# A change to a kernel

A Trainium2 kernel in Tile. Each change is traced through the code before it is run; then its result is given, and at the end why.

## The inputs

The reference program's inputs, by name, type and shape:

~~~text
x: float32 [32, 128, 64, 64]
L0_conv_kernels: float32 [4, 128, 128, 3, 3]
L0_conv_fc_w: float32 [4, 128]
L0_conv_fc_b: float32 [4]
L1_attn_w_down: float32 [16, 128]
L1_attn_b_down: float32 [16]
L1_attn_in_proj_w: float32 [48, 16]
L1_attn_in_proj_b: float32 [48]
L1_attn_out_proj_w: float32 [16, 16]
L1_attn_out_proj_b: float32 [16]
L1_attn_w_up: float32 [128, 16]
L1_attn_b_up: float32 [128]
L1_attn_gate: float32 [1]
L1_attn_ln_gamma: float32 [128]
L1_attn_ln_beta: float32 [128]
L1_ffn_W: float32 [128, 128]
L1_ffn_V: float32 [128, 128]
L1_ffn_gamma: float32 [128]
L1_ffn_beta: float32 [128]
~~~

## The kernel

This version passes the check below. Parts that the changes do not touch are left out, as marked.

~~~python
from contextlib import ExitStack
import concourse.bass as bass
import concourse.tile as tile
from concourse import mybir
from concourse.masks import make_identity
from concourse._compat import with_exitstack
F32 = mybir.dt.float32
AF = mybir.ActivationFunctionType
ALU = mybir.AluOpType
AX = mybir.AxisListType
P = 128
EPS = 1e-5
H = W = 64
T = H * W
BLK = 512
NBLK = T // BLK
NK = 4
NH = 4
HD = 4
DK = NH * HD
WIN = 144
HALF = WIN // 2
NWG = 7
GT = NWG * WIN
GH = GT // 2
CH = 128
SUB = 16
NR = 20
# ... lines 29 to 60 left out
):
    nc = tc.nc
    NB = x.shape[0]
# ... lines 64 to 66 left out
    ctx.enter_context(nc.allow_non_contiguous_dma(reason="small weights laid out once"))
    const = ctx.enter_context(tc.tile_pool(name="const", bufs=1))
    dram = ctx.enter_context(tc.tile_pool(name="dram", bufs=1, space=bass.MemoryType.DRAM))
    x2_d = dram.tile([NB, P, T], F32, name="x2_d")
    z_d = dram.tile([NB, P, T], F32, name="z_d")
# ... lines 72 to 108 left out
    fWT = const.tile([P, P], F32, name="fWT")
    nc.sync.dma_start(fWT, ffn_WT)
    fVT = const.tile([P, P], F32, name="fVT")
# ... lines 112 to 114 left out
    bdr = const.tile([P, DK], F32, name="bdr")
    nc.sync.dma_start(bdr, b_down.partition_broadcast(P))
    ipr = const.tile([P, 3 * DK], F32, name="ipr")
    nc.sync.dma_start(ipr, in_proj_b.partition_broadcast(P))
    ipT = const.tile([DK, 3 * DK], F32, name="ipT")
    nc.sync.dma_start(ipT, in_projT)
    okf = const.tile([P, 1], F32, name="okf")
    oki = const.tile([P, 1], mybir.dt.int32, name="oki")
    with tc.tile_pool(name="sb1", bufs=1) as sb1, tc.tile_pool(
        name="ps1", bufs=1, space=bass.MemoryType.PSUM
    ) as ps1:
# ... lines 126 to 136 left out
        nc.vector.tensor_reduce(xmax, xm, axis=AX.X, op=ALU.max)
# ... lines 138 to 142 left out
        nc.vector.scalar_tensor_tensor(qk, r_ps, xmax, ipr, ALU.mult, ALU.add)
        pr_ = sb1.tile([P, NH, HD], F32, name="pr_")
# ... lines 145 to 147 left out
        sm = sb1.tile([P, NH], F32, name="sm")
        nc.vector.tensor_reduce(sm, pr_, axis=AX.X, op=ALU.add)
        smx = sb1.tile([P, 1], F32, name="smx")
        nc.vector.tensor_reduce(smx, sm, axis=AX.X, op=ALU.max)
        nc.vector.tensor_scalar(okf, smx, 60.0 / HD**-0.5, None, ALU.is_le)
        nc.vector.tensor_copy(oki, okf)
    okv = const.tile([P, 1], mybir.dt.int32, name="okv")
    with tc.tile_pool(name="sb2", bufs=1) as sb2, tc.tile_pool(
        name="ps2", bufs=1, space=bass.MemoryType.PSUM
    ) as ps2:
# ... lines 158 to 162 left out
        nc.vector.tensor_reduce(vr, va_, axis=AX.X, op=ALU.add)
        vt_ = ps2.tile([P, P], F32, name="vt_")
        nc.tensor.transpose(vt_, vr.to_broadcast([P, P]), ident)
        vm = sb2.tile([P, 1], F32, name="vm")
        nc.vector.tensor_reduce(vm, vt_, axis=AX.X, op=ALU.max)
# ... lines 168 to 174 stand in the diff
            keep = pa.enter_context(tc.tile_pool(name="keep", bufs=1))
            big = pa.enter_context(tc.tile_pool(name="big", bufs=2))
            one = pa.enter_context(tc.tile_pool(name="one", bufs=1))
            two = pa.enter_context(tc.tile_pool(name="two", bufs=2))
            sml = pa.enter_context(tc.tile_pool(name="sml", bufs=2))
            p_sc = pa.enter_context(tc.tile_pool(name="p_sc", bufs=1, space=bass.MemoryType.PSUM))
            p_nm = pa.enter_context(tc.tile_pool(name="p_nm", bufs=2, space=bass.MemoryType.PSUM))
            p_1 = pa.enter_context(tc.tile_pool(name="p_1", bufs=1, space=bass.MemoryType.PSUM))
            def sc_tile():
                return p_sc.tile([P, 4, BLK], F32, name="sc")
            def nm_tile():
                return p_nm.tile([P, BLK], F32, name="nm")
            def kept(shape, name, fill=None):
                t = keep.tile(shape, F32, name=name)
                if fill is not None:
# ... lines 190 to 192 left out
            for i, n in enumerate(("wqB", "wkB", "wvB")):
                t = kept([P, P], n, 0.0)
                for g in range(NQ):
                    r = slice(16 * g, 16 * g + 16)
                    nc.sync.dma_start(t[r, r], in_projT[:, i * DK : (i + 1) * DK])
                wqkv.append(t)
# ... lines 199 to 202 left out
            for g in range(NQ):
                r = slice(16 * g, 16 * g + 16)
# ... lines 205 to 210 left out
            mqk = kept([P, 2 * NH], "mqk")
            nc.vector.tensor_reduce(
                mqk, memb.rearrange("p (q g) -> p g q", q=4), axis=AX.X, op=ALU.add
            )
            m16 = kept([P, 8], "m16")
            nc.vector.tensor_reduce(
                m16, ident.rearrange("p (g k) -> p g k", k=16), axis=AX.X, op=ALU.add
            )
            mvt = kept([P, 2, 2, 2, NH, HD], "mvt")
            for q1 in range(2):
                for u in range(2):
                    nc.vector.tensor_copy(
                        mvt[:, q1, :, u],
                        m16.rearrange("p (b h o) -> p b h o", b=2, o=1).to_broadcast([P, 2, NH, HD]),
                    )
            VEf = kept([P, NWG * NQ * NH * NR + 32 - NR], "VE", 0.0)
            VE = VEf[:, 0 : NWG * NQ * NH * NR].rearrange("p (w h o) -> p w h o", h=NH, o=NR)
            VTf = kept([P, NWG * NQ * NR + 32 - NR], "VT", 0.0)
            VT = VTf[:, 0 : NWG * NQ * NR].rearrange("p (w o) -> p w o", o=NR)
            for h in range(NH):
# ... lines 231 to 248 left out
            nc.vector.tensor_reduce(aw[:, DK:NR], bv, axis=AX.X, op=ALU.add)
# ... lines 250 to 255 left out
            wps = nm_tile()
            wmn = kept([P, 1], "wmn")
            for q in range(4):
                r = slice(32 * q, 32 * q + NR)
                nc.tensor.matmul(wps[r, 0:P], aw, wuT, start=True, stop=True)
                nc.vector.tensor_reduce(wmn[r], wps[r, 0:P], axis=AX.X, op=ALU.add)
                nc.vector.tensor_scalar_mul(wmn[r], wmn[r], 1.0 / P)
                nc.vector.tensor_scalar(
                    wc[r], wps[r, 0:P], wmn[r], ghalf[r], ALU.subtract, ALU.mult
                )
            gbp = nm_tile()
# ... lines 267 to 273 left out
            nc.vector.tensor_reduce(
                r4,
                ident.rearrange("p (q r) -> p r q", q=4)[:, 0:2],
                axis=AX.X,
                op=ALU.add,
# ... lines 279 to 283 left out
            s4 = kept([P, NH], "s4")
            nc.vector.tensor_reduce(
                s4,
                ident.rearrange("p (q r) -> p r q", q=4)[:, NR : NR + NH],
                axis=AX.X,
                op=ALU.add,
            )
            nc.vector.tensor_copy(
                spr[:, 0:DK].rearrange("p (h f) -> p h f", f=HD),
                s4.rearrange("p (h o) -> p h o", o=1).to_broadcast([P, NH, HD]),
            )
            nc.vector.tensor_copy(spr[:, DK:NR], s4)
            gx = kept([P, H + 2, W + 2], "gx", 0.0)
            base = [HALF * (q // 2) + 2 * GT * (q % 2) for q in range(4)]
            nc.scalar.preload_act_table_set("natural_log_exp_and_others")
            def inv_dev(dst, var, t, pool):
                l = pool.tile([P, t], F32, name=f"rl{t}")
                nc.scalar.activation(l, var, AF.Ln, bias=eps)
                y = pool.tile([P, t], F32, name=f"ry{t}")
                nc.scalar.activation(y, l, AF.Exp, scale=-0.5)
                nc.vector.tensor_mul(l, y, y)
# ... lines 305 to 312 stand in the diff
                        nc.tensor.matmul(
                            var[32 * c : 32 * c + 32, 0:UNIT],
                            avg[:, 32 - r : 64 - r],
                            sq[:, s],
                            start=(r == 0),
                            stop=(r == 1),
# ... lines 319 to 324 stand in the diff
                        nc.tensor.matmul(
                            ps[:, c, UNIT * r : UNIT * (r + 1)],
                            row[32 * c : 32 * c + 32, r],
                            rs[32 * c : 32 * c + 32],
                            start=True,
# ... lines 330 to 343 stand in the diff
                    nc.tensor.matmul(ps, cen, src[:, s], start=True, stop=True)
                    nc.scalar.activation(
# ... lines 346 to 382 stand in the diff
                nc.vector.tensor_add(co, lg_ps[:, 0:NK], fcb)
                nc.scalar.activation(co, co, AF.Exp, scale=-1.0)
                nc.vector.tensor_scalar(co, co, 1e30, 1.0, ALU.min, ALU.add)
                nc.vector.reciprocal(co, co)
                nc.scalar.activation(co, co, AF.Exp)
                cs = sml.tile([P, 1], F32, name="cs")
                nc.vector.tensor_reduce(cs, co, axis=AX.X, op=ALU.add)
                nc.vector.reciprocal(cs, cs)
                nc.vector.tensor_scalar(co, co, cs, gr, ALU.mult, ALU.mult)
                wb = one.tile([P, 9, P], F32, name="wb")
                nc.vector.tensor_scalar_mul(wb, kT[:, 0], co[:, 0:1])
                for k in range(1, NK):
# ... lines 395 to 403 stand in the diff
                    for t in range(9):
                        di, dj = t // 3, t % 3
                        nc.tensor.matmul(
                            ps,
                            wb[:, t, :],
                            gx[:, 8 * i + di : 8 * i + di + 8, dj : dj + W],
# ... lines 410 to 416 stand in the diff
                        gm,
                        gx[:, 1 + 8 * i : 9 + 8 * i, 1 : W + 1],
# ... lines 419 to 434 stand in the diff
                    for q in range(4):
                        o = base[q] + k * GH
                        nc.tensor.matmul(
                            ps[32 * q : 32 * q + 32, k, 0:GH],
                            wd,
                            zt[:, o : o + GH],
                            start=True,
                            stop=True,
                        )
# ... lines 444 to 450 stand in the diff
                    xb.rearrange("p (u m j) -> p m u j", u=2, j=16),
                )
                gf = gt[:, 0].rearrange("p m d -> p (m d)")
                qs = one.tile([P, GT], F32, name="qs")
                ks = one.tile([P, GT], F32, name="ks")
                ps = sc_tile()
                for i, wt in enumerate((wqB, wkB)):
                    for c in range(2):
                        n = 32 - c
                        nc.tensor.matmul(
                            ps[:, 2 * i + c, 0 : 16 * n],
                            wt,
                            gf[:, BLK * c : BLK * c + 16 * n],
# ... lines 464 to 467 left out
                nc.scalar.activation(
                    qs.rearrange("p (m d r) -> p m d r", m=NWG, r=9),
                    pf[:, 0:GT].rearrange("p (m r d) -> p m d r", m=NWG, r=9),
                    AF.Identity,
# ... lines 472 to 479 stand in the diff
                        [P, NWG, 8, DK]
                    ),
                )
                kt = one.tile([P, 2, NWG, NH, 16], F32, name="kt")
                for u in range(2):
                    for h in range(NH):
                        nc.gpsimd.tensor_scalar_mul(
                            kt[:, u, :, h, :],
                            ks.rearrange("p (m t) -> p m t", t=WIN)[:, :, P:WIN],
                            mqk[:, NH * u + h : NH * u + h + 1],
                        )
                ps = sc_tile()
                for m in range(NWG):
                    nc.tensor.matmul(
                        ps[:, m // 4, P * (m % 4) : P * (m % 4 + 1)],
                        gf[:, WIN * m : WIN * m + P],
# ... lines 496 to 499 left out
                for m in range(NWG):
                    nc.tensor.matmul(
                        ps[:, 2 + m // 4, P * (m % 4) : P * (m % 4 + 1)],
                        gtt[:, m].rearrange("p g k -> p (g k)"),
# ... lines 504 to 508 left out
                nc.scalar.copy(
                    VEv,
                    pf[:, 0 : NWG * P].rearrange("p (w h f) -> p w h f", h=NH, f=HD),
                )
                nc.vector.tensor_mul(
                    VT.rearrange("p (m g) o -> p m g o", g=NQ)[:, :, :, 0:DK],
                    pf[:, 2 * BLK : 2 * BLK + NWG * P].rearrange("p (m g o) -> p m g o", g=NQ, o=DK),
                    mvt.rearrange("p a b u h f -> p (a b u) (h f)")
# ... lines 517 to 529 stand in the diff
                            nc.tensor.matmul(
                                ap[32 * q : 32 * q + 32, o],
                                VEf[:, v : v + 32],
                                ex[:, q, h, :],
                                start=(hp == 0 and h == 0),
                                stop=(hp == 1 and h == 1),
                            )
                    if hp == 0:
                        for q in range(4):
                            v = NR * (NQ * m + 2 * q + u)
                            nc.tensor.matmul(
                                ap[32 * q : 32 * q + 32, o],
                                VTf[:, v : v + 32],
                                ext[:, q // 2, :],
# ... lines 544 to 554 stand in the diff
                    qe = two.tile([P, NH, WIN], F32, name="qe")
                    for h in range(NH):
                        nc.gpsimd.tensor_scalar_mul(
                            qe[:, h, :], qs[:, o : o + WIN], mqk[:, NH * u + h : NH * u + h + 1]
                        )
                    for hp in range(2):
                        ps = sc_tile()
                        for q in range(4):
                            r = slice(32 * q, 32 * q + 32)
                            nc.tensor.matmul(
                                ps[:, q, 0 : 2 * WIN],
                                ks[r, o : o + P],
                                qe[r, 2 * hp : 2 * hp + 2, :],
# ... lines 568 to 570 left out
                        if hp == 0:
                            for q in range(4):
                                r = slice(32 * q, 32 * q + 32)
                                t = 64 * (q % 2)
                                nc.tensor.matmul(
                                    ps[t : t + 64, q, 2 * WIN : 3 * WIN],
                                    kt[r, u, m],
                                    qs[r, o : o + WIN],
                                    start=True,
                                    stop=True,
# ... lines 581 to 587 stand in the diff
                            ex.rearrange("p q h t -> p q (h t)"),
                            ps[:, :, 0 : 2 * WIN],
                            AF.Exp,
                            scale=HD**-0.5,
                        )
                        if hp == 0:
                            ext = one.tile([P, 2, WIN], F32, name="ext")
                            for i in range(2):
                                nc.scalar.activation(
                                    ext[64 * i : 64 * i + 64],
                                    ps[64 * i : 64 * i + 64, i::2, 2 * WIN : 3 * WIN],
                                    AF.Exp,
# ... lines 600 to 640 stand in the diff
                        r = slice(32 * q, 32 * q + NR)
                        nc.tensor.matmul(ps[:, q, 0:GH], wc[r], av[r, c], start=True, stop=True)
                    zs = zt[:, 0 : 4 * GT].rearrange("p (a t) -> p a t", a=2)[:, :, c]
                    nc.vector.scalar_tensor_tensor(
                        zs, ps[:, 0:2, 0:GH], gbc, zs, ALU.add, ALU.add
                    )
                    zs = zt[:, HALF : HALF + 4 * GT].rearrange("p (a t) -> p a t", a=2)[:, :, c]
                    if k < 3:
                        nc.vector.tensor_add(zs, zs, ps[:, 2:4, 0:GH])
                    else:
# ... lines 651 to 723 stand in the diff
            NG5 = NH * (HD + 1)
            avg = keep.tile([P, 2 * P], F32, name="avg")
            nc.vector.memset(avg, 0.0)
            nc.vector.memset(avg[:, P : P + 1], 1.0 / P)
            row = keep.tile([P, NBLK, P], F32, name="row")
            nc.vector.tensor_copy(
                row, ident[:, 0:NBLK].rearrange("p (i o) -> p i o", o=1).to_broadcast([P, NBLK, P])
# ... lines 731 to 745 left out
            for q in range(4):
# ... lines 747 to 749 left out
                for u in range(2):
                    r = slice(32 * q + 16 * u, 32 * q + 16 * u + 16)
# ... lines 752 to 758 left out
            nc.vector.tensor_reduce(
                five,
                ident.rearrange("p (h f) -> p h f", f=32)[:, :, HD],
                axis=AX.X,
                op=ALU.add,
            )
            nc.vector.tensor_add(bk, bk, five)
            aw = keep.tile([DK, NH, HD + 1], F32, name="aw")
            nc.sync.dma_start(aw[:, :, 0:HD], out_proj_w.rearrange("e (h f) -> e h f", f=HD))
            bv = keep.tile([DK, NH, HD], F32, name="bv")
# ... lines 769 to 772 left out
            nc.vector.tensor_reduce(aw[:, :, HD], bv, axis=AX.X, op=ALU.add)
# ... lines 774 to 779 left out
            with tc.tile_pool(name="ps0", bufs=1, space=bass.MemoryType.PSUM) as ps0:
# ... lines 781 to 785 left out
            big = pa.enter_context(tc.tile_pool(name="big", bufs=2))
            one = pa.enter_context(tc.tile_pool(name="one", bufs=1))
            wrk = pa.enter_context(tc.tile_pool(name="wrk", bufs=2))
            sml = pa.enter_context(tc.tile_pool(name="sml", bufs=3))
# ... lines 790 to 792 left out
            gx = keep.tile([P, H + 2, W + 2], F32, name="gx")
# ... lines 794 to 797 left out
            for i in range(2):
                va = keep.tile([HALF, 2 * NWG, NH, 32], F32, name=f"va{i}")
# ... lines 800 to 806 left out
                return p_av.tile([P, BLK], F32, name="av")
            def norm(src, dst):
                var = av_tile()
                for i in range(NBLK):
# ... lines 811 to 813 left out
                    sq = wrk.tile([P, BLK], F32, name="sq")
# ... lines 815 to 819 left out
                rs = wrk.tile([P, BLK], F32, name="rs")
# ... lines 821 to 823 left out
            def spread(rs, i):
                ps = mm_tile()
                nc.tensor.matmul(ps, row[:, i, :], rs, start=True, stop=True)
                return ps
            def front(b):
                xt = big.tile([P, T], F32, name="xt")
# ... lines 830 to 832 left out
                st = sml.tile([P, NBLK, 6], F32, name="st")
# ... lines 834 to 839 left out
                gm = sml.tile([P, 1], F32, name="gm")
# ... lines 841 to 870 left out
                wb = one.tile([P, 9, P], F32, name="wb")
# ... lines 872 to 889 left out
                zt = big.tile([P, T + 8], F32, name="zt")
                nc.gpsimd.memset(zt[:, T:], 0.0)
                rs = norm(xt, zt)
# ... lines 893 to 897 left out
            def attention(zt):
                base = [HALF * (q // 2) + 2 * GT * (q % 2) for q in range(4)]
                xb = one.tile([P, 2 * GT], F32, name="xb")
# ... lines 901 to 920 left out
                for g in range(8):
# ... lines 922 to 926 left out
                    qs = wrk.tile([P, GT], F32, name="qs")
                    ks = wrk.tile([P, 2, GH], F32, name="ks")
                    for wt in (wq, wk):
# ... lines 930 to 934 left out
                        if wt is wq:
                            for c in range(2):
                                nc.scalar.activation(
# ... lines 938 to 940 left out
                                    bias=bq,
# ... lines 942 to 944 left out
                    va = vas[g % 2]
# ... lines 946 to 960 left out
                    for m in range(nw):
                        o = m * WIN
                        for pr in range(2):
# ... lines 964 to 974 left out
                            nc.vector.tensor_reduce(
# ... lines 976 to 979 left out
                                axis=AX.X,
# ... lines 981 to 994 left out
                    av = wrk.tile([P, GT], F32, name="avs")
                    for m0 in range(0, nw, 3):
                        ms = range(m0, min(m0 + 3, nw))
                        ap = av_tile()
                        for m in ms:
                            o = m * WIN
                            for pr in range(2):
# ... lines 1002 to 1012 left out
                                ex = sml.tile([HALF, 2, 2 * WIN], F32, name="ex")
# ... lines 1014 to 1016 left out
                                for j in range(2):
                                    h = 2 * pr + j
                                    for c in range(2):
                                        nc.tensor.matmul(
                                            ap[32 * h : 32 * h + 32, (m - m0) * WIN : (m - m0 + 1) * WIN],
                                            va[:, 2 * m + c, h, :],
                                            ex[:, j, c * WIN : (c + 1) * WIN],
# ... lines 1024 to 1026 left out
                        n = len(ms) * WIN
                        nc.scalar.copy(av[:, m0 * WIN : m0 * WIN + n], ap[:, 0:n])
                    n = nt // 8
                    ps = sc_tile()
                    tp = ps.rearrange("p a b -> p (a b)").rearrange("p (i h f) -> p i h f", h=NH, f=32)
                    for i in range(8):
                        nc.tensor.transpose(
                            tp[:n, i].rearrange("p h f -> p (h f)"), av[:, i * n : (i + 1) * n], ident
                        )
                    rd = sml.tile([P, 8, NH, 1], F32, name="rd")
                    nc.vector.reciprocal(rd[:n], tp[:n, :, :, HD : HD + 1])
                    on = sml.tile([P, 8, NH, HD + 1], F32, name="on")
                    nc.vector.tensor_mul(
                        on[:n], tp[:n, :, :, 0 : HD + 1], rd[:n].to_broadcast([n, 8, NH, HD + 1])
# ... lines 1041 to 1048 left out
                    oc = one.tile([NG5, GT], F32, name="oc")
                    nc.scalar.copy(
                        oc[:, 0:nt].rearrange("p (a b) -> p a b", a=2), ps[:NG5, :, 0 : 4 * n]
                    )
                    if t0 == 0:
                        nc.vector.tensor_scalar_mul(oc[:, 0:HALF], oc[:, 0:HALF], 2.0)
                    if t0 == 3 * GT:
                        nc.vector.tensor_scalar_mul(oc[:, GT - HALF : GT], oc[:, GT - HALF : GT], 2.0)
                    for i in range(2):
# ... lines 1058 to 1065 left out
                        s = slice(t0 + 4 * n * i, t0 + 4 * n * (i + 1))
                        if q < 2:
                            nc.vector.scalar_tensor_tensor(
                                zt[:, s], ps[:, 0 : 4 * n], gb, zt[:, s], ALU.add, ALU.add
# ... lines 1070 to 1072 left out
                nc.vector.tensor_scalar_add(zt[:, 4 * GT : T], zt[:, 4 * GT : T], gb)
            def tail(b, xt, zt):
                rs = norm(zt, zt)
                for i in range(NBLK):
                    s = slice(i * BLK, (i + 1) * BLK)
                    ps = spread(rs, i)
                    nc.vector.scalar_tensor_tensor(zt[:, s], zt[:, s], gam, ps, ALU.mult, ALU.mult)
# ... lines 1080 to 1093 stand in the diff
                nxt = front(b + 1) if b + 1 < NB else None
                attention(cur[1])
                tail(b, *cur)
                cur = nxt
    with tc.If(small > 0) as arm:
        images()
    with arm.Else():
        images_by_shift()
# ... lines 1102 to 1108 stand in the diff
    nc.vector.tensor_mul(shf, bmv[:, 0:1], scl)
    nc.vector.tensor_sub(shf, fb, shf)
    def by_runs():
        with ExitStack() as pb:
            zp = pb.enter_context(tc.tile_pool(name="zp", bufs=NSTR + 1))
            xp = pb.enter_context(tc.tile_pool(name="xp", bufs=2))
            hp = pb.enter_context(tc.tile_pool(name="hp", bufs=2))
            kp = pb.enter_context(tc.tile_pool(name="kp", bufs=1))
            p_v = pb.enter_context(tc.tile_pool(name="p_v", bufs=2, space=bass.MemoryType.PSUM))
            NG = NB // NI
            zs = {}
            def load(g):
                if g < NG:
                    zs[g] = zp.tile([P, NI, NRUN, RUN], F32, name="zr")
                    for i in range(NI):
                        nc.sync.dma_start(
                            zs[g][:, i].rearrange("p c r -> p (c r)"), z_d[g * NI + i]
                        )
            for g in range(NSTR + 1):
                load(g)
            def stream(j):
                yw = []
                for i in range(2):
                    y = kp.tile([P, NI, NRUN], F32, name=f"yw{j}_{i}")
                    nc.vector.memset(y, 0.0)
                    yw.append(y)
                for g in range(j, NG, NSTR):
                    zt = zs[g]
                    for r in range(RUN - WARM, RUN):
                        y, z = yw[r % 2][:, :, 1:], zt[:, :, 0 : NRUN - 1, r]
                        if r == RUN - WARM:
                            nc.scalar.activation(y, z, AF.Sigmoid, bias=shf, scale=scl)
                        else:
                            h = hp.tile([P, NI, NRUN], F32, name=f"h{j}")
# ... lines 1143 to 1146 left out
                            nc.vector.scalar_tensor_tensor(
                                h[:, :, 1:], z, scl, ps[:, :, 1:], ALU.mult, ALU.add
                            )
                            nc.scalar.activation(y, h[:, :, 1:], AF.Sigmoid, bias=shf)
                        yield
                    prev = yw[(RUN - 1) % 2]
                    for r in range(RUN):
                        h = hp.tile([P, NI, NRUN], F32, name=f"h{j}")
                        ps = p_v.tile([P, NI, NRUN], F32, name=f"v{j}")
                        nc.tensor.matmul(ps, fVT, prev, start=True, stop=True)
                        nc.vector.scalar_tensor_tensor(
                            h, zt[:, :, :, r], scl, ps, ALU.mult, ALU.add
                        )
                        prev = zt[:, :, :, r]
                        nc.scalar.activation(prev, h, AF.Sigmoid, bias=shf)
                        yield
# ... lines 1163 to 1169 left out
            step = 0
# ... lines 1171 to 1178 left out
    def by_steps():
        with ExitStack() as pb:
# ... lines 1181 to 1187 left out
            def load(k):
                s = slice(k * CH, (k + 1) * CH)
                zk = io.tile([P, NB, CH], F32, name="zk")
                nc.sync.dma_start(zk, z_d[:, :, s].rearrange("b c t -> c b t"))
                xk = io.tile([P, NB, CH], F32, name="xk")
                nc.sync.dma_start(xk, x2_d[:, :, s].rearrange("b c t -> c b t"))
                return zk, xk
# ... lines 1195 to 1230 left out
def kernel(**inputs):
# ... lines 1232 to 1261 left out
    for name, v in given.items():
        v = _np.ascontiguousarray(v)
        arrays[f"in_{name}_dram"] = v
        args.append(
            nc.dram_tensor(
# ... lines 1267 to 1269 left out
    for i, (shape, dtype) in enumerate(_OUTS):
        dt = _mybir.dt.from_np(_np.dtype(dtype))
        args.append(nc.dram_tensor(f"out_{i}_dram", shape, dt, kind="ExternalOutput").ap())
# ... lines 1273 to 1276 left out
~~~

## The check

Each version is built for the chip and then run in the instruction-level simulator with its race detector on. The run must end, and the outputs must be finite and agree with the reference within bounds. A version can fail by a data race, a semaphore race, a deadlock, NaN or inf, wrong values, a read of memory that it has not written, or a refusal by the build. The simulator fills memory that was never written with NaN and refuses most reads of bytes that still belong to an earlier tile. Tile gives a tile its slot at its first write; tiles of one tag take their slots in the order in which the code first writes them, while other ready work may be reordered; a deadlock over slots is found when the kernel is built.

## Change 1, to the kernel above

~~~diff
--- before.py
+++ after.py
@@ -168,7 +168,7 @@
         nc.vector.tensor_scalar(vm, vm, 1.2, None, ALU.is_le)
         nc.vector.tensor_copy(okv, vm)
     contr = nc.values_load(okv[0:1, 0:1], min_val=0, max_val=1)
-    bnst = const.tile([P, NB * NBLK, 6], F32, name="bnst")
+    bnmv = const.tile([P, NB, 2], F32, name="bnmv")
     small = nc.values_load(oki[0:1, 0:1], min_val=0, max_val=1)
     def images():
         with ExitStack() as pa:
@@ -305,8 +305,8 @@
                 nc.vector.scalar_tensor_tensor(l, var, EPS, l, ALU.add, ALU.mult)
                 nc.vector.tensor_scalar(l, l, -0.5, 1.5, ALU.mult, ALU.add)
                 nc.vector.tensor_mul(dst, y, l)
-            def spread_dev(sq, tag):
-                var = p_1.tile([P, BLK], F32, name=tag)
+            def deviations(sq):
+                var = p_1.tile([P, BLK], F32, name="va")
                 for r in range(2):
                     for c in range(4):
                         s = slice(BLK * c + UNIT * r, BLK * c + UNIT * (r + 1))
@@ -319,6 +319,8 @@
                         )
                 rs = two.tile([P, UNIT], F32, name="rs")
                 inv_dev(rs, var[:, 0:UNIT], UNIT, one)
+                return rs
+            def spread(rs):
                 ps = sc_tile()
                 for r in range(2):
                     for c in range(4):
@@ -330,14 +332,10 @@
                             stop=True,
                         )
                 return ps.rearrange("p c t -> p (c t)")
-            def squares(late):
-                if not late:
-                    return one.tile([P, 4 * BLK], F32, name="sq")
-                return one.tile([P, 2, 4, 2, WIN], F32, name="ex")
-            def flat(t):
-                return t if len(t.shape) == 2 else t.rearrange("p a q h t -> p (a q h t)")[:, 0 : 4 * BLK]
-            def centre(src, dst, h, late):
-                sq = flat(squares(late))
+            def part(h):
+                return slice(4 * BLK * h, 4 * BLK * (h + 1))
+            def centre(src, dst, h, tag):
+                sq = one.tile([P, 4 * BLK], F32, name=tag)
                 for i in range(4 * h, 4 * h + 4):
                     s = slice(i * BLK, (i + 1) * BLK)
                     ps = nm_tile()
@@ -346,37 +344,43 @@
                         sq[:, (i - 4 * h) * BLK : (i - 4 * h + 1) * BLK], ps, AF.Square
                     )
                     nc.vector.tensor_copy(dst[:, s], ps)
-                    yield 1
+                    yield 0.86, 0.8 if i % 4 < 3 else 1.2
                 return sq
             def load(b):
+                while b and ("conv", b - 1) not in done:
+                    yield
                 for i in range(4):
                     nc.sync.dma_start(
                         gx[:, 1 + 16 * i : 17 + 16 * i, 1 : W + 1], x[b, :, 16 * i : 16 * i + 16, :]
                     )
+                yield 0, 12
                 st = sml.tile([P, NBLK, 6], F32, name="st")
                 for i in range(NBLK):
                     nc.vector.bn_stats(st[:, i, :], gx[:, 1 + 8 * i : 9 + 8 * i, 1 : W + 1])
                 mv = sml.tile([P, 2], F32, name="mv")
                 nc.vector.bn_aggr(mv, st.rearrange("p i s -> p (i s)"))
+                yield 0, 6
                 gm_ps = nm_tile()
                 nc.tensor.matmul(gm_ps[:, 0:1], grp, mv[:, 0:1], start=True, stop=True)
                 gm = sml.tile([P, 1], F32, name="gm")
                 nc.vector.tensor_copy(gm, gm_ps[:, 0:1])
-                yield 1
-                nc.gpsimd.tensor_scalar(
-                    gx[:, 1 : H + 1, 1 : W + 1], gx[:, 1 : H + 1, 1 : W + 1], gm, None, ALU.subtract
-                )
+                ngm = sml.tile([P, 1], F32, name="ngm")
+                nc.vector.tensor_scalar_mul(ngm, gm, -1.0)
+                for i in range(4):
+                    g = gx[:, 1 + 16 * i : 17 + 16 * i, 1 : W + 1]
+                    nc.scalar.activation(g, g, AF.Identity, bias=ngm)
                 dev = sml.tile([P, 1], F32, name="dev")
                 nc.vector.tensor_sub(dev, mv[:, 0:1], gm)
                 cv = sml.tile([P, 1], F32, name="cv")
                 nc.vector.scalar_tensor_tensor(cv, dev, dev, mv[:, 1:2], ALU.mult, ALU.add)
                 gv_ps = nm_tile()
+                yield 0.1, 1.0
                 nc.tensor.matmul(gv_ps[:, 0:1], grp, cv, start=True, stop=True)
                 gr = sml.tile([P, 1], F32, name="gr")
                 inv_dev(gr, gv_ps[:, 0:1], 1, sml)
                 pl = one.tile([P, P], F32, name="pl")
                 nc.vector.tensor_scalar_mul(pl, dev.to_broadcast([P, P]), gr)
-                yield 1
+                yield 0.1, 2.5
                 lg_ps = nm_tile()
                 nc.tensor.matmul(lg_ps[:, 0:NK], pl, fcwT, start=True, stop=True)
                 co = sml.tile([P, NK], F32, name="co")
@@ -395,9 +399,12 @@
                     nc.vector.scalar_tensor_tensor(
                         wb, kT[:, k], co[:, k : k + 1], wb, ALU.mult, ALU.add
                     )
-                yield 1
-                return wb, gm
-            def conv(wb, gm):
+                yield 0.1, 7.0
+                done["load", b] = wb, gm
+            def conv(b):
+                while ("load", b) not in done or (b > 1 and ("x2", b - 2) not in done):
+                    yield
+                wb, gm = done["load", b]
                 xt = big.tile([P, T], F32, name="xt")
                 for i in range(NBLK):
                     ps = nm_tile()
@@ -410,7 +417,8 @@
                             start=(t == 0),
                             stop=(t == 8),
                         )
-                        yield 1
+                        if t < 8:
+                            yield 0.86, 0
                     nc.vector.scalar_tensor_tensor(
                         xt[:, i * BLK : (i + 1) * BLK].rearrange("p (h w) -> p h w", w=W),
                         ps.rearrange("p (h w) -> p h w", w=W),
@@ -419,16 +427,26 @@
                         ALU.add,
                         ALU.add,
                     )
-                return xt
-            def project(xt):
+                    yield 0.86, 0
+                done["conv", b] = xt
+            def project(b):
+                while ("conv", b) not in done or (b > 1 and ("tail", b - 2) not in done):
+                    yield
+                yield 0, 1.0
+                xt = done["conv", b]
                 zt = big.tile([P, T + 8], F32, name="zt")
                 nc.gpsimd.memset(zt[:, T:], 0.0)
-                for h in range(2):
-                    sq = yield from centre(xt, zt, h, False)
-                    ps = spread_dev(sq, "va")
-                    s = slice(4 * BLK * h, 4 * BLK * (h + 1))
-                    nc.vector.tensor_mul(zt[:, s], zt[:, s], ps)
-                    yield 1
+                sq = yield from centre(xt, zt, 0, "sq")
+                rs = deviations(sq)
+                yield 0.9, 0
+                sq = yield from centre(xt, zt, 1, "sq")
+                ps = spread(rs)
+                nc.vector.tensor_mul(zt[:, part(0)], zt[:, part(0)], ps)
+                rs = deviations(sq)
+                yield 2.0, 4.5
+                ps = spread(rs)
+                nc.vector.tensor_mul(zt[:, part(1)], zt[:, part(1)], ps)
+                yield 1.1, 2.6
                 xb = two.tile([P, 2 * GT], F32, name="w8")
                 ps = sc_tile()
                 for k in range(4):
@@ -444,7 +462,9 @@
                 nc.scalar.activation(
                     xb.rearrange("p (k t) -> p k t", k=4), ps[:, :, 0:GH], AF.Identity, bias=bd
                 )
-                yield 1
+                yield 3.4, 4.8
+                while b and ("sets", b - 1) not in done:
+                    yield
                 gt = one.tile([P, 2, 9 * NWG, DK], F32, name="gt")
                 nc.vector.transpose(
                     gt.rearrange("p c m d -> p m c d"),
@@ -472,8 +492,8 @@
                     bias=bqB,
                 )
                 nc.scalar.activation(ks, pf[:, 2 * BLK : 2 * BLK + GT], AF.Identity, bias=bkB)
-                yield 1
-                gtt = one.tile([P, NWG, 8, 16], F32, name="gtt")
+                yield 3.4, 2.6
+                gtt = xb[:, 0 : NWG * P].rearrange("p (m g k) -> p m g k", m=NWG, g=8)
                 nc.gpsimd.tensor_copy(
                     gtt,
                     gf.rearrange("p (m r d) -> p m r d", r=9, d=DK)[:, :, 8:9].to_broadcast(
@@ -517,13 +537,16 @@
                     .rearrange("p (m g) o -> p m g o", m=1)
                     .to_broadcast([P, NWG, NQ, DK]),
                 )
-                yield 1
-                return zt, qs, ks, kt
-            def attend(zt, qs, ks, kt):
+                yield 4.6, 2.0
+                done["proj", b] = zt, qs, ks, kt
+            def attend(b):
+                while ("proj", b) not in done:
+                    yield
+                zt, qs, ks, kt = done["proj", b]
                 av = two.tile([P, 2 * GT], F32, name="w8")
                 def weighted(s, ap, hp, ex, ext):
                     u, m = s // NWG, s % NWG
-                    o = slice(WIN * (s % 3), WIN * (s % 3 + 1))
+                    o = slice(WIN * (m % 3), WIN * (m % 3 + 1))
                     for h in range(2):
                         for q in range(4):
                             v = NR * (NH * (NQ * m + 2 * q + u) + 2 * hp + h)
@@ -544,11 +567,11 @@
                                 start=False,
                                 stop=False,
                             )
-                    elif s % 3 == 2 or s == 2 * NWG - 1:
-                        c = slice(WIN * (s - s % 3), WIN * (s + 1))
-                        nc.vector.tensor_copy(av[:, c], ap[:, 0 : WIN * (s % 3 + 1)])
+                    elif m % 3 == 2 or m == NWG - 1:
+                        c = slice(WIN * (s - m % 3), WIN * (s + 1))
+                        nc.vector.tensor_copy(av[:, c], ap[:, 0 : WIN * (m % 3 + 1)])
                 held = None
-                exs = squares(True)
+                exs = one.tile([P, 2, 4, 2, WIN], F32, name="ex")
                 for s in range(2 * NWG):
                     u, m = s // NWG, s % NWG
                     o = m * WIN
@@ -581,7 +604,7 @@
                                 )
                         if held is not None:
                             weighted(*held)
-                        if hp == 0 and s % 3 == 0:
+                        if hp == 0 and m % 3 == 0:
                             ap = p_1.tile([P, BLK], F32, name="av")
                         ex = exs[:, hp]
                         nc.scalar.activation(
@@ -600,41 +623,53 @@
                                     scale=HD**-0.5,
                                 )
                         held = (s, ap, hp, ex, ext)
-                        yield 1
+                        yield (1.3, 1.8) if hp == 0 else (1.3, 0.8)
+                    if s == NWG:
+                        done["sums", b, 0] = av, zt
                 weighted(*held)
-                yield 1
-                cd = one.tile([P, GT // 4], F32, name="cd")
+                yield 0.5, 0
+                done["sums", b, 1] = av, zt
+                done["sets", b] = True
+            def divide(b, u):
+                while ("sums", b, u) not in done or (u and ("div", b, 0) not in done):
+                    yield
+                yield 0, 0.8
+                av, zt = done["sums", b, u]
+                t = slice(GT * u, GT * (u + 1))
+                cd = two.tile([P, GT // 8], F32, name="cd")
                 for q in range(4):
                     nc.sync.dma_start(
                         cd[32 * q : 32 * q + 32],
-                        av[32 * q + DK : 32 * q + NR].rearrange("h (c t) -> h c t", c=8),
+                        av[32 * q + DK : 32 * q + NR, t].rearrange("h (c t) -> h c t", c=8),
                     )
                 nc.vector.reciprocal(cd, cd)
                 for q in range(4):
                     nc.sync.dma_start(
-                        av[32 * q + NR : 32 * q + NR + NH].rearrange("h (c t) -> h c t", c=8),
+                        av[32 * q + NR : 32 * q + NR + NH, t].rearrange("h (c t) -> h c t", c=8),
                         cd[32 * q : 32 * q + 32],
                     )
-                yield 1
+                yield 0, 11.0
                 ps = sc_tile()
-                for c in range(4):
+                for c in range(2):
                     for q in range(4):
                         r = slice(32 * q, 32 * q + NR + NH)
+                        o = GT * u + GH * c
                         nc.tensor.matmul(
                             ps[32 * q : 32 * q + 32, c, 0:GH],
                             spr[r],
-                            av[r, GH * c : GH * (c + 1)],
+                            av[r, o : o + GH],
                             start=True,
                             stop=True,
                         )
-                av4 = av.rearrange("p (c t) -> p c t", c=4)
-                nc.vector.tensor_mul(av4, av4, ps[:, :, 0:GH])
-                nc.vector.tensor_scalar_mul(av[0:32, 0:HALF], av[0:32, 0:HALF], 2.0)
-                nc.vector.tensor_scalar_mul(
-                    av[32:64, 2 * GT - HALF :], av[32:64, 2 * GT - HALF :], 2.0
-                )
-                yield 1
-                for k in range(4):
+                av2 = av[:, t].rearrange("p (c t) -> p c t", c=2)
+                nc.vector.tensor_mul(av2, av2, ps[:, 0:2, 0:GH])
+                if u == 0:
+                    nc.vector.tensor_scalar_mul(av[0:32, 0:HALF], av[0:32, 0:HALF], 2.0)
+                else:
+                    e = slice(2 * GT - HALF, 2 * GT)
+                    nc.vector.tensor_scalar_mul(av[32:64, e], av[32:64, e], 2.0)
+                yield 1.8, 1.7
+                for k in (2 * u, 2 * u + 1):
                     ps = sc_tile()
                     c = slice(GH * k, GH * (k + 1))
                     for q in range(4):
@@ -651,73 +686,88 @@
                         nc.vector.tensor_add(zs[:, 0], zs[:, 0], ps[:, 2, 0:GH])
                         n = GH - WIN
                         nc.vector.tensor_add(zs[:, 1, 0:n], zs[:, 1, 0:n], ps[:, 3, 0:n])
-                    yield 1
+                    yield 0.9, 2.6
+                done["div", b, u] = True
+            def tail(b):
+                while ("div", b, 1) not in done:
+                    yield
+                xt, zt = done["conv", b], done["proj", b][0]
                 nc.vector.tensor_scalar_add(zt[:, 4 * GT : T], zt[:, 4 * GT : T], gbc)
-            def tail(b, xt, zt):
-                for h in range(2):
-                    s = slice(4 * BLK * h, 4 * BLK * (h + 1))
-                    sq = flat(squares(True))
-                    nc.scalar.activation(sq, zt[:, s], AF.Square)
-                    ps = spread_dev(sq, "av")
+                def squares(h):
+                    sq = one.tile([P, 4 * BLK], F32, name="sq3")
+                    nc.scalar.activation(sq, zt[:, part(h)], AF.Square)
+                    return sq
+                def second(h, rs):
+                    ps = spread(rs)
+                    s = part(h)
                     nc.vector.scalar_tensor_tensor(zt[:, s], zt[:, s], gam, ps, ALU.mult, ALU.mult)
                     nc.vector.scalar_tensor_tensor(xt[:, s], zt[:, s], bet, xt[:, s], ALU.add, ALU.add)
                     nc.sync.dma_start(x2_d[b, :, s], xt[:, s])
-                    yield 1
-                for h in range(2):
-                    s = slice(4 * BLK * h, 4 * BLK * (h + 1))
-                    sq = yield from centre(xt, zt, h, True)
-                    ps = spread_dev(sq, "av")
-                    nc.vector.tensor_mul(zt[:, s], zt[:, s], ps)
-                    yield 1
-                for i in range(NBLK):
-                    s = slice(i * BLK, (i + 1) * BLK)
-                    ps = nm_tile()
-                    nc.tensor.matmul(ps, fWT, zt[:, s], start=True, stop=True)
-                    nc.vector.bn_stats(bnst[:, b * NBLK + i, :], ps)
-                    nc.scalar.copy(zt[:, s], ps)
-                    if i % 4 == 3:
-                        h = i // 4
-                        s = slice(4 * BLK * h, 4 * BLK * (h + 1))
-                        nc.sync.dma_start(z_d[b, :, s], zt[:, s])
-                    yield 1
-            def run(g):
-                while True:
+                def last(h, st):
+                    for i in range(4 * h, 4 * h + 4):
+                        s = slice(i * BLK, (i + 1) * BLK)
+                        ps = nm_tile()
+                        nc.tensor.matmul(ps, fWT, zt[:, s], start=True, stop=True)
+                        nc.vector.bn_stats(st[:, i, :], ps)
+                        nc.scalar.copy(zt[:, s], ps)
+                        yield 0.86, 0.8
+                    nc.sync.dma_start(z_d[b, :, part(h)], zt[:, part(h)])
+                sq = squares(0)
+                yield 0, 2.2
+                rs0 = deviations(sq)
+                sq = squares(1)
+                yield 0.9, 3.4
+                second(0, rs0)
+                rs1 = deviations(sq)
+                yield 2.0, 5.2
+                sq = yield from centre(xt, zt, 0, "sq3")
+                second(1, rs1)
+                rs0 = deviations(sq)
+                yield 2.0, 5.2
+                sq = yield from centre(xt, zt, 1, "sq3")
+                done["x2", b] = True
+                ps = spread(rs0)
+                nc.vector.tensor_mul(zt[:, part(0)], zt[:, part(0)], ps)
+                rs1 = deviations(sq)
+                yield 2.0, 3.0
+                st = sml.tile([P, NBLK, 6], F32, name="st3")
+                yield from last(0, st)
+                ps = spread(rs1)
+                nc.vector.tensor_mul(zt[:, part(1)], zt[:, part(1)], ps)
+                yield 1.1, 2.6
+                yield from last(1, st)
+                nc.vector.bn_aggr(bnmv[:, b, :], st.rearrange("p i s -> p (i s)"))
+                done["tail", b] = True
+            done = {}
+            pa.enter_context(tc.manual_schedule())
+            jobs = []
+            for b in range(NB):
+                for stage, g in enumerate(
+                    (tail(b), divide(b, 0), divide(b, 1), attend(b), project(b), load(b), conv(b))
+                ):
+                    jobs.append([min(stage, 5) if stage < 6 else 100, b, g, 0.0])
+            now = 0.0
+            while jobs:
+                went = False
+                near = jobs[0][1] + 3
+                for job in sorted(
+                    (j for j in jobs if j[1] <= near and j[3] <= now), key=lambda j: (j[0] == 100, j[1], j[0])
+                ):
                     try:
-                        next(g)
-                    except StopIteration as e:
-                        return e.value
-            def merge(*stages):
-                left = {i: g for i, (g, _) in enumerate(stages)}
-                due = [0.0] * len(stages)
-                got = [None] * len(stages)
-                while left:
-                    for i, (_, n) in enumerate(stages):
-                        due[i] += n
-                        while i in left and due[i] >= 1:
-                            due[i] -= 1
-                            try:
-                                next(left[i])
-                            except StopIteration as e:
-                                got[i] = e.value
-                                del left[i]
-                return got
-            def nothing():
-                return None
-                yield
-            pa.enter_context(tc.manual_schedule())
-            NSET = 2 * 2 * NWG
-            xt = run(conv(*run(load(0))))
-            at = run(project(xt))
-            wg = run(load(1)) if NB > 1 else None
-            for b in range(NB):
-                more = b + 1 < NB
-                nxt, _ = merge((conv(*wg) if more else nothing(), 72 / NSET), (attend(*at), 1))
-                wg, nat, _ = merge(
-                    (load(b + 2) if b + 2 < NB else nothing(), 0.5),
-                    (project(nxt) if more else nothing(), 1),
-                    (tail(b, xt, at[0]), 1),
-                )
-                xt, at = nxt, nat
+                        took = next(job[2])
+                    except StopIteration:
+                        jobs.remove(job)
+                        went = True
+                        break
+                    if took is not None:
+                        now += took[0]
+                        job[3] = now + took[1]
+                        went = True
+                        break
+                if not went:
+                    later = [j[3] for j in jobs if j[3] > now]
+                    assert later, "no step can be taken"
+                    now = min(later)
     def images_by_shift():
         with ExitStack() as pa:
             keep = pa.enter_context(tc.tile_pool(name="keep", bufs=1))
@@ -1080,14 +1130,16 @@
                     nc.vector.scalar_tensor_tensor(xt[:, s], zt[:, s], bet, xt[:, s], ALU.add, ALU.add)
                 nc.sync.dma_start(x2_d[b], xt)
                 rs = norm(xt, zt)
+                st3 = sml.tile([P, NBLK, 6], F32, name="st3")
                 for i in range(NBLK):
                     s = slice(i * BLK, (i + 1) * BLK)
                     ps = spread(rs, i)
                     nc.vector.tensor_mul(zt[:, s], zt[:, s], ps)
                     wp = mm_tile()
                     nc.tensor.matmul(wp, fWT, zt[:, s], start=True, stop=True)
-                    nc.vector.bn_stats(bnst[:, b * NBLK + i, :], wp)
+                    nc.vector.bn_stats(st3[:, i, :], wp)
                     nc.scalar.copy(zt[:, s], wp)
+                nc.vector.bn_aggr(bnmv[:, b, :], st3.rearrange("p i s -> p (i s)"))
                 nc.sync.dma_start(z_d[b], zt[:, 0:T])
             cur = front(0)
             for b in range(NB):
@@ -1102,7 +1154,16 @@
     scl = const.tile([P, 1], F32, name="scl")
     shf = const.tile([P, 1], F32, name="shf")
     bmv = const.tile([P, 2], F32, name="bmv")
-    nc.vector.bn_aggr(bmv, bnst.rearrange("p i s -> p (i s)"))
+    bms = const.tile([P, 6], F32, name="bms")
+    bma = const.tile([P, NB], F32, name="bma")
+    nc.vector.tensor_copy(bma, bnmv[:, :, 0])
+    nc.vector.bn_stats(bms, bma)
+    nc.vector.bn_aggr(bmv, bms)
+    bva = const.tile([P, 1], F32, name="bva")
+    nc.vector.tensor_reduce(bva, bnmv[:, :, 1], axis=AX.X, op=ALU.add)
+    nc.vector.scalar_tensor_tensor(
+        bmv[:, 1:2], bva, 1.0 / NB, bmv[:, 1:2], ALU.mult, ALU.add
+    )
     nc.scalar.activation(scl, bmv[:, 1:2], AF.Sqrt, bias=eps)
     nc.vector.reciprocal(scl, scl)
     nc.vector.tensor_mul(scl, scl, fg)
~~~

### Trace

1. The diff in order.
   - `bnst` becomes `bnmv` [P, NB, 2] in const.
   - `spread_dev` splits into `deviations` (PSUM tag `va`, tag `rs`) and `spread` (tag `sc`).
   - `squares`/`flat` go; `centre` takes a tag, `sq` or the new `sq3`.
   - `load`, `conv`, `project`, `attend` become generators gated by `done`. The mean is now subtracted from `gx` on ScalarE through `ngm`.
   - `gtt` becomes a view of `xb` (tag `w8`).
   - `attend` groups the `av` bank by `m % 3`.
   - `divide(b, u)` handles one half of `av`; `cd` is [P, 126] in pool `two`.
   - `tail` is pipelined with `rs0`/`rs1` and `st3`.
   - A timed job loop replaces `merge`.
   - The other arm gets `st3`; the final statistics are combined from per-image pairs.

2. Method for slots. The order is manual, so on each engine the traced order is the issue order. A first write that finds no free slot hangs if the older holders' last accesses stand later in that order on the same engine. Each tag needs a count of holders alive across yields.

3. `sc` (bufs=1, four banks). In `project` each `sc_tile()` is written and read before the next yield. In `attend`, both Exp reads precede `yield (1.3, 1.8) if hp == 0 else (1.3, 0.8)`. In `divide`, `tensor_mul(av2, av2, ps[:, 0:2, 0:GH])` precedes its yield. Both users of `spread` consume it before the next yield. No `sc` tile crosses a yield.

4. `nm` (bufs=2). `conv` writes at t=0 and yields eight times before its read, so one slot stays held. `centre`, `last`, `gm_ps` and `lg_ps` write and read inside one step. `gv_ps` is created before `yield 0.1, 1.0`, but its first write comes after it. Can two `conv` jobs hold both slots? `conv(b+1)` needs `("load", b+1)`, and that load waits for `("conv", b)`. So there is one long holder, and short users turn over in the other slot, slots being taken from the free ones.

5. PSUM `va` and `av`. `deviations` has no yield between its matmuls and the last read of `var`. `ap` crosses yields, but `project(b+1)` stops at `while b and ("sets", b - 1) not in done`, so attends do not overlap. Banks: 4 + 2 + 1 + 1 = 8, unchanged.

6. The new grouping. s=2, m=2: columns 0:432. s=5: 432:864. s=6, m=6: a new `ap`, `c` = 864:1008, width 144. At s=7, hp=0, `weighted(*held)` for s=6 runs before the new `ap`. s=9, m=2: 1008:1440. s=13, m=6: 1872:2016. All 2016 columns are written. Each column group ends before the next `start` clears the bank's bits in that quadrant. By the Trainium skill's PSUM page that clearing leaves the data in place, so finished groups survive.

7. Is `("sums", b, 0)` set too early? It is set after both hp steps of s=7. The copy for s=6 was issued at s=7, hp=0. `divide(b, 0)` touches only 0:1008 and attend then writes from 1008 on. In `cd`, 4 rows × 8 × 126 = 32 × 126, which matches. `av` rows 20 to 23 are first written by the full-row copy, then by the DMA. `divide(b, 1)` waits for `("div", b, 0)`.

8. `w8` (bufs=2), with `xb` now living longer. Could `xb(b+1)` meet both `av(b)` and `av(b-1)`? `project(b+1)` requires `("tail", b-1)`, and tail requires `("div", b-1, 1)`, the last access of `av(b-1)`. At `xb(b+1)` only `av(b)` can be alive. When `av(b+1)` is first written, `project(b+1)` has finished, so only `av(b)` may remain. For b=1 that gate is absent. `load(1)` starts after `conv(0)` with delays near 28, then `conv(1)` takes 72 × 0.86 ≈ 62, while `project(0)` has about 46 units and higher priority. `xb(0)` is gone by then.

9. `gtt` over `xb`: 7 × 128 = 896 ≤ 2016 columns. The GpSimd copy reads `gf` and overwrites `xb` after the transpose read it; the tile history orders that. Both are SBUF, legal for GpSimd.

10. `rs` (bufs=2). `project` holds one over the second `centre`, then `spread(rs)` precedes the next `deviations`. `tail` does the same: `second(0, rs0)` before `rs1`, `second(1, rs1)` before the new `rs0`, `spread(rs0)` before the last. That is one holder each, two in all.

11. `sq3`, bufs=1. Each `deviations(sq)` precedes the next `sq3` write in one tail. Could tail(b+1) overlap tail(b)? Step sums give tail about 60 units. attend(b+1) needs about 73 plus divide's 11 and more, and lower b is served first. The tails stay apart. `xt` and `zt` (bufs=2) are gated by `("x2", b-2)` and `("tail", b-2)`.

12. `gx`, `wb`, `gm`: `load(b+1)` waits for `conv(b)`, their last reader. `ngm` is written before its ScalarE read. Identity plus bias −gm gives x − gm; the zero border is untouched. `qs`, `ks`, `kt`, VE and VT are rewritten only after `sets`.

13. `tail` order. `centre(..., 0, ...)` rewrites `zt` part 0 after `second(0)`; `second(1)` uses part 1, before `centre(..., 1, ...)`. Values match the old order.

14. Statistics. Total variance is the variance of image means plus the mean of image variances, with equal counts of 4096. `bms` [P, 6] feeds `bn_aggr`; `bva * 1/NB + bmv[:, 1:2]` is that sum. Both arms write all `bnmv`.

15. The job loop. A closed gate yields None and the loop moves on. Each gate points to an earlier stage or a lower b, and `near` admits b+3, so the assertion does not fire. The sort key never compares generators.

16. SBUF growth: `sq3` +8192, `gtt` −3584, `cd` 2 × 504 against 1008, zero, `st3` +384, `ngm` about +64, `bnst` to `bnmv` −184·NB. Net is about +5 KB. Large tiles: `xt`/`zt` 65600, `gx` 17424, VE/VT 22496, kT 18432, `w8` 16128, sq and sq3 16384, `ex` 9216, about 36000 of other work tiles. That is near 202 KB of about 212,800 bytes, with weights to add. The left-out lines decide the remainder; the total cannot be formed.

17. Weighing. No data fault and no slot cycle follows from the printed lines. The riskiest new access is the `xb(b+1)` write into `w8`, closed by the `("tail", b - 2)` gate in `project`. What remains is tight SBUF space and conv's long hold on `nm`. The forecast is that the version should pass.

Verdict before the run: it passes the check (chance of passing: 73 in 100).

### Result

The version passed the check. It also gave the right result on a Trainium2 chip.

## Why change 1 passed

A near version read memory that it had not written, or went out of bounds:

~~~text
RuntimeError: Attempt to read data for sbuf tensor w8_774 (id: 108) accessed memory that's partially uninitialized
~~~

From that version to this one:

~~~diff
--- before.py
+++ after.py
@@ -547,5 +547,5 @@
                 def weighted(s, ap, hp, ex, ext):
                     u, m = s // NWG, s % NWG
-                    o = slice(WIN * (s % 3), WIN * (s % 3 + 1))
+                    o = slice(WIN * (m % 3), WIN * (m % 3 + 1))
                     for h in range(2):
                         for q in range(4):
@@ -568,7 +568,7 @@
                                 stop=False,
                             )
-                    elif s % 3 == 2 or s == 2 * NWG - 1:
-                        c = slice(WIN * (s - s % 3), WIN * (s + 1))
-                        nc.vector.tensor_copy(av[:, c], ap[:, 0 : WIN * (s % 3 + 1)])
+                    elif m % 3 == 2 or m == NWG - 1:
+                        c = slice(WIN * (s - m % 3), WIN * (s + 1))
+                        nc.vector.tensor_copy(av[:, c], ap[:, 0 : WIN * (m % 3 + 1)])
                 held = None
                 exs = one.tile([P, 2, 4, 2, WIN], F32, name="ex")
@@ -605,5 +605,5 @@
                         if held is not None:
                             weighted(*held)
-                        if hp == 0 and s % 3 == 0:
+                        if hp == 0 and m % 3 == 0:
                             ap = p_1.tile([P, BLK], F32, name="av")
                         ex = exs[:, hp]
~~~

The place where the near version broke is the hand-over of the first half of `av` to `divide(b, 0)`. `attend` sets `done["sums", b, 0]` after both steps of s=7, and `divide` then reads columns 0:1008, starting with the DMA from `av[32 * q + DK : 32 * q + NR, t]`.

Here s=6 has m=6, so `elif m % 3 == 2 or m == NWG - 1` fires. `weighted` for s=6, hp=1 is issued in s=7, hp=0, and copies 864:1008. All 1008 columns are therefore written before the flag.

In the near version `s % 3` puts s=6, 7 and 8 in one PSUM tile. Its copy of 864:1296 waits for s=8, hp=1, whose `weighted` is issued in s=9, hp=0. The flag is set when `attend` resumes after the last yield of s=7, and that same resume also issues s=8, hp=0. `divide(b, 0)` may run from then on, while only 0:864 is filled. `w8_774` carries the tag of `av`, and "partially uninitialized" fits 144 missing columns. The message does not name the reading instruction; the DMA into `cd` is the likely one. The rule, a tile range that a DMA reads must be written in the code's order before the read, fits the message, which itself says only that the memory read was partially uninitialized.

The trace in hindsight. The forecast was right. Steps 6 and 7 decided it: they recount to 0:432, 432:864 and 864:1008, with the last copy issued in s=7, hp=0, ahead of the flag. Step 17 instead ranked the `w8` slot reuse as the riskiest access; the near run points to the `av` hand-over.

Step 8 says `project(0)` has "about 46 units"; its yields add up to 22.28 + 24.7 = 46.98, about 47, which leaves its conclusion standing. Step 11 gives `tail` about 60 units; its yields add up to 21.76 + 35.2 = 56.96, about 57, which only widens the gap it argues from. Step 16's net of about +5 KB leaves out its own term of −184·NB bytes, which with NB = 32 is −5888 bytes, so by its own terms there is no growth.

Step 4 leaned on free-slot allocation, and step 16 on left-out weights and an estimate of "about 36000" bytes. The result settles both doubts for the build: the slots are found and the space fits. The chip run also gave the right result.

To carry over. When a consumer is split to start on half of a tile under a manual order, check that the producer's batching boundaries (here, groups of three windows per PSUM tile) end at that half, and that the last copy into it is issued before the ready flag.
